# A change to a kernel

A Trainium2 kernel in raw Bass for eight cores. Each change is traced through the code before it is run; then its result is given, and at the end why.

## The inputs

From the reference program:

~~~python
kernel_name = 'mk_seq_postln_d1_jaxref_1024_e854fa'
def setup_inputs(seed: int = 0):
    np.random.seed(seed)
    _w = jnp.asarray
    def _L0_attn_setup():
        import jax, jax.numpy as jnp
        import numpy as np
        B, S, D = (2, 2048, 1024)
        H = 16
        HD = D // H
        def _rope_tables(seq_len, head_dim, dtype):
            pos = jnp.arange(seq_len, dtype=dtype)
            inv = jnp.power(10000.0, -2.0 * jnp.arange(head_dim // 2, dtype=dtype) / head_dim)
            ang = pos[:, None] * inv[None, :]
            cos_pos = jnp.repeat(jnp.cos(ang), 2, axis=-1)
            sin_pos = jnp.repeat(jnp.sin(ang), 2, axis=-1)
            return (cos_pos, sin_pos)
        def _rotate_half_interleaved(x):
            x2 = jnp.stack([-x[..., 1::2], x[..., 0::2]], axis=-1)
            return x2.reshape(x.shape)
        key = jax.random.key(seed)
        ks = jax.random.split(key, 4)
        scale = 1.0 / np.sqrt(D)
        return {'hidden_states': jax.random.normal(ks[0], (B, S, D), jnp.float32), 'Wq': jax.random.normal(ks[1], (D, D), jnp.float32) * scale, 'bq': jnp.zeros((D,), jnp.float32), 'Wk': jax.random.normal(ks[2], (D, D), jnp.float32) * scale, 'bk': jnp.zeros((D,), jnp.float32), 'Wv': jax.random.normal(ks[3], (D, D), jnp.float32) * scale, 'bv': jnp.zeros((D,), jnp.float32)}
    _L0_attn_in = _L0_attn_setup()
    def _L0_ffn_setup():
        import jax, jax.numpy as jnp
        import numpy as np
        DIM = 1024
        def _reference_tuple_inner(x, W_r, W_k, W_v, mu_r, mu_k):
            B, T, C = x.shape
            x_prev = jnp.concatenate([jnp.zeros((B, 1, C), x.dtype), x[:, :-1, :]], axis=1)
            xr = mu_r * x + (1.0 - mu_r) * x_prev
            xk = mu_k * x + (1.0 - mu_k) * x_prev
            r = jax.nn.sigmoid(jnp.einsum('btc,dc->btd', xr, W_r))
            k = jnp.einsum('btc,dc->btd', xk, W_k)
            k_act = jnp.square(jax.nn.relu(k))
            out = r * jnp.einsum('btc,dc->btd', k_act, W_v)
            new_state = x[:, -1, :]
            return (out, new_state)
        key = jax.random.key(seed)
        ks = jax.random.split(key, 6)
        B, T, C = (8, 2048, DIM)
        x = jax.random.normal(ks[0], (B, T, C), dtype=jnp.float32)
        s = 1.0 / np.sqrt(C)
        W_r = jax.random.uniform(ks[1], (C, C), jnp.float32, -s, s)
        W_k = jax.random.uniform(ks[2], (C, C), jnp.float32, -s, s)
        W_v = jax.random.uniform(ks[3], (C, C), jnp.float32, -s, s)
        mu_r = jax.random.uniform(ks[4], (C,), jnp.float32)
        mu_k = jax.random.uniform(ks[5], (C,), jnp.float32)
        return {'x': x, 'W_r': W_r, 'W_k': W_k, 'W_v': W_v, 'mu_r': mu_r, 'mu_k': mu_k}
    _L0_ffn_in = _L0_ffn_setup()
    _d = {
        "L0_attn_hidden_states": _L0_attn_in["hidden_states"],
        "L0_attn_Wq": _L0_attn_in["Wq"],
        "L0_attn_bq": _L0_attn_in["bq"],
        "L0_attn_Wk": _L0_attn_in["Wk"],
        "L0_attn_bk": _L0_attn_in["bk"],
        "L0_attn_Wv": _L0_attn_in["Wv"],
        "L0_attn_bv": _L0_attn_in["bv"],
        "L0_ffn_W_r": _L0_ffn_in["W_r"],
        "L0_ffn_W_k": _L0_ffn_in["W_k"],
        "L0_ffn_W_v": _L0_ffn_in["W_v"],
        "L0_ffn_mu_r": _L0_ffn_in["mu_r"],
        "L0_ffn_mu_k": _L0_ffn_in["mu_k"],
    }
    _x0 = _d["L0_attn_hidden_states"]
    _d["L0_attn_hidden_states"] = jax.random.normal(jax.random.fold_in(jax.random.key(seed), 1), (2, 8192, 1024), dtype=_x0.dtype)
    del _x0
    return _d
~~~

## The kernel

This version passes the check below. Parts that the changes do not touch are left out, as marked.

~~~python
import numpy as np
import ml_dtypes
from contextlib import ExitStack
import concourse.bass as bass
import concourse.mybir as mybir
from concourse.bass_utils import run_bass_kernel_spmd
F32 = mybir.dt.float32
BF16 = mybir.dt.bfloat16
AF = mybir.ActivationFunctionType
ALU = mybir.AluOpType
AX = mybir.AxisListType
BF = ml_dtypes.bfloat16
NCORE = 8
SWAP = [i ^ 1 for i in range(32)]
class Cfg:
    def __init__(self, S=8192, OWN=2048):
# ... lines 17 to 19 left out
        self.NCC = 8
        self.HP = 8
        self.FRAME = OWN + 1
        self.NSUB = OWN // 128 + 1
        self.KT = S // 512
        self.KC = S // 128
        self.NQT = OWN // 512
        self.DT = [(o, min(512, self.FRAME - o)) for o in range(1, self.FRAME, 512)]
def exp_groups(nunit, per_hp):
    out = []
    u = 0
    while u < nunit:
        n = 2 - u % 5 if u % 5 < 2 else 5 - u % 5
        n = min(n, (u // per_hp + 1) * per_hp - u)
# ... lines 34 to 59 stand in the diff
    S, D, HP, NCC = cfg.S, cfg.D, cfg.HP, cfg.NCC
    OWN, FRAME = cfg.OWN, cfg.FRAME
    KT, KC, NSUB, NQT = cfg.KT, cfg.KC, cfg.NSUB, cfg.NQT
    di = lambda n, sh, dt=F32: nc.dram_tensor(n, sh, dt, kind="ExternalInput").ap()
    x_own_d = di("x_own", [FRAME, D])
# ... lines 65 to 67 left out
    bq_d = di("bq_t", [128, HP]); bk_d = di("bk_t", [128, HP])
# ... lines 69 to 78 left out
    v_sp = nc.dram_tensor("v_spill", [HP, 128, 4, 16 * 130], BF16).ap()
    ctx_sp = nc.dram_tensor("ctx_spill", [FRAME, D], F32).ap()
    es = ExitStack()
    def sem(n):
        return es.enter_context(nc.semaphore(n))
# ... lines 84 to 87 left out
    bq_sb = sbt(es, "bq_sb", [128, HP], F32)
    bk_sb = sbt(es, "bk_sb", [128, HP], F32)
# ... lines 90 to 93 left out
    ident32_sb = sbt(es, "ident32_sb", [128, 128], F32)
    sel_sb = sbt(es, "sel_sb", [128, KT, 32], BF16)
    ones_sb = sbt(es, "ones_sb", [1, 128], BF16)
    maskprev_sb = sbt(es, "maskprev_sb", [128, 1], F32)
    epsv_sb = sbt(es, "epsv_sb", [128, 1], F32)
    mhat_sb = sbt(es, "mhat_sb", [128, HP], F32)
    mtmp_sb = sbt(es, "mtmp_sb", [1, 16], F32)
    mneg_bf = sbt(es, "mneg_bf", [1, 2], BF16)
    nrm_sb = sbt(es, "nrm_sb", [32, 8], F32)
    esq = ExitStack()
    kd = [[sbt(esq, f"kd{b}{h}", [128, S // 2], BF16) for h in range(2)] for b in range(2)]
    qd = [[sbt(esq, f"qd{b}{h}", [128, OWN], BF16) for h in range(2)] for b in range(2)]
    qb = [sbt(esq, f"qb{b}", [128, 4], BF16) for b in range(2)]
    v_sb = sbt(esq, "v_sb", [128, 2 * KC * 130], BF16)
# ... lines 108 to 110 left out
    bvb_sb = sbt(esq, "bvb_sb", [128, D], F32)
    xb = [sbt(esq, f"xb{i}", [128, NCC * 512], BF16) for i in range(3)]
    cs_sb = [sbt(esq, f"cs_sb{i}", [128, 1024], BF16) for i in range(2)]
    kpre = [sbt(esq, f"kpre{i}", [128, 512], BF16) for i in range(2)]
    qpre = [sbt(esq, f"qpre{i}", [128, 512], BF16) for i in range(2)]
    qbpre = sbt(esq, "qbpre", [128, 1], BF16)
# ... lines 117 to 119 left out
    ksq = [sbt(esq, f"ksq{i}", [128, 512], BF16) for i in range(4)]
    qsq = [sbt(esq, f"qsq{i}", [128, 512], BF16) for i in range(4)]
    qbsq = sbt(esq, "qbsq", [128, 1], BF16)
    v5 = v_sb.rearrange("p (b k h d) -> p b k h d", b=2, k=KC, h=2)
    v4 = v_sb.rearrange("p (b k x) -> p b k x", b=2, k=KC)
# ... lines 125 to 159 left out
    for kt in range(KT):
# ... lines 161 to 164 left out
    def rope(dve, pre, n, kind, cs, out):
        w = 1 if kind == "QB" else 512
        o = 511 if kind == "QB" else 0
        dve.stream_shuffle(rk_sb[:, 0:w], pre[:, 0:w], SWAP)
        dve.tensor_tensor(t2_sb[:, 0:w], pre[:, 0:w], cs[:, o:o + w], ALU.mult)
        dve.drain()
        dve.tensor_tensor(t1_sb[:, 0:w], rk_sb[:, 0:w], cs[:, 512 + o:512 + o + w], ALU.mult)
        dve.drain()
    def add_k(dve, b, kt):
        for h in range(2):
            for half in range(2):
                r = dve.tensor_tensor(
                    kd[b][h][half * 64:half * 64 + 64, kt * 256:(kt + 1) * 256],
                    t1_sb[h * 64:h * 64 + 64, half * 256:(half + 1) * 256],
                    t2_sb[h * 64:h * 64 + 64, half * 256:(half + 1) * 256], ALU.add)
        return r
    def add_q(dve, b, qt):
        for h in range(2):
            for half in range(2):
                r = dve.tensor_tensor(
                    qd[b][h][half * 64:half * 64 + 64, qt * 512:(qt + 1) * 512],
                    t1_sb[h * 64:h * 64 + 64, :], t2_sb[h * 64:h * 64 + 64, :], ALU.add)
        return r
    def add_qb(dve, b):
        for h in range(2):
            for half in range(2):
                r = dve.tensor_tensor(
                    qb[b][half * 64:half * 64 + 64, 2 * h + half:2 * h + half + 1],
                    t1_sb[h * 64:h * 64 + 64, 0:1], t2_sb[h * 64:h * 64 + 64, 0:1], ALU.add)
        return r
    def guard_products(dve, ps):
        n2 = ps[0:1, 0:64].rearrange("p (t n s) -> p t s n", t=2, s=2)
        dve.reduce_max(mtmp_sb[:, 0:4].rearrange("p (t s) -> p t s", t=2), n2, axis=AX.X)
        dve.drain()
        return dve.tensor_tensor(mtmp_sb[:, 4:6], mtmp_sb[:, 0:2], mtmp_sb[:, 2:4], ALU.mult)
    def guard_negative(dve):
        dve.reduce_max(mtmp_sb[:, 10:11], mtmp_sb[:, 8:10], axis=AX.X)
        dve.drain()
        return dve.tensor_scalar(mneg_bf[:, 0:1], mtmp_sb[:, 10:11], -1.02 / 8.0, None, ALU.mult)
    def guard_root(act):
        act.activation(mtmp_sb[:, 6:8], mtmp_sb[:, 4:6], AF.Ln, bias=0.0, scale=1.0)
        act.drain()
        return act.activation(mtmp_sb[:, 8:10], mtmp_sb[:, 6:8], AF.Exp, bias=0.0, scale=0.5)
    with nc.Block("phA") as blkA:
# ... lines 209 to 343 left out
        def _(act):
            act.wait_ge(a_const, 16 * 10)
            n = 0
            def evict():
# ... lines 348 to 355 left out
                if kind == "QB":
                    act.activation(qbpre[:, :], psa_k[n % 2][:, 0:1], AF.Identity,
                                   bias=bq_sb[:, 0:1], scale=1.0).then_inc(a_kpre, 1)
                else:
                    pre, bias = ((kpre, bk_sb) if kind == "K" else (qpre, bq_sb))
                    act.activation(pre[kt % 2][:, :], psa_k[n % 2][:, :], AF.Identity,
                                   bias=bias[:, 0:1], scale=1.0).then_inc(a_kpre, 1)
# ... lines 363 to 386 left out
        def _(dve):
# ... lines 388 to 393 left out
            def rotate():
# ... lines 395 to 398 left out
                pre = {"K": kpre[kt % 2], "Q": qpre[kt % 2], "QB": qbpre}[kind]
                rope(dve, pre, 0, kind, cs_sb[(KT - 1 if kind == "QB" else kt) % 2], None)
                if kind == "K":
                    add_k(dve, 0, kt).then_inc(a_rope, 1)
                elif kind == "Q":
                    add_q(dve, 0, kt).then_inc(a_rope, 1)
                else:
                    add_qb(dve, 0).then_inc(a_rope, 1)
                dve.drain()
            def v_evict(kt, c4):
# ... lines 409 to 417 left out
                dve.tensor_tensor(vsa5[g % 2][:, :, c4, kt % 4, :, 0:64], ps[:, 2:4], bb[:, 2:4],
                                  ALU.add).then_inc(a_vfree, 1)
# ... lines 420 to 422 left out
            for kt in range(KT):
# ... lines 424 to 431 left out
                if kt % 4 == 1 and kt > 4:
                    dve.wait_ge(a_nfull, kt // 4)
                    dve.reduce_max(nrm_sb[:, kt // 4 - 1:kt // 4], psa_n[0:32, :], axis=AX.X
# ... lines 435 to 437 left out
            dve.reduce_max(nrm_sb[:, 3:4], psa_n[0:32, :], axis=AX.X)
            dve.drain()
            dve.reduce_max(nrm_sb[:, 5:6], nrm_sb[:, 0:4], axis=AX.X).then_inc(a_nfree, 1)
            dve.wait_ge(a_nfull, 5)
            dve.reduce_max(nrm_sb[:, 4:5], psa_n[0:32, :], axis=AX.X).then_inc(a_nfree, 1)
            dve.wait_ge(a_nfull, 6)
            guard_products(dve, psa_n).then_inc(a_msq, 1)
            dve.wait_ge(a_root, 1)
            guard_negative(dve).then_inc(a_mneg, 1)
            dve.wait_ge(a_nfull, 7)
            dve.tensor_copy(mhat_sb[:, 0:1], psa_n[:, 0:1])
    esa.close()
    esb = ExitStack()
    pt_sb = sbt(esb, "pt_sb", [128, 15 * 512], BF16)
    ptb_sb = sbt(esb, "ptb_sb", [128, 128], BF16)
    vsb = [sbt(esb, f"vsb{i}", [128, 4 * 4 * 130], BF16) for i in range(2)]
    ctxT = [sbt(esb, f"ctxT{i}", [128, 512], F32) for i in range(2)]
    ctxn = [sbt(esb, f"ctxn{i}", [128, 512], F32) for i in range(2)]
    rl_sb = sbt(esb, "rl_sb", [128, 4], F32)
    bnd_sb = sbt(esb, "bnd_sb", [2, 128], F32)
    brl_sb = sbt(esb, "brl_sb", [2, 2], F32)
    ps_s = pst(esb, "ps_s", [128, 5 * 512])
    ps_x = pst(esb, "ps_x", [128, 512])
    ps_y = pst(esb, "ps_y", [128, 512])
    ps_j = pst(esb, "ps_j", [128, 512])
    vsb5 = [v.rearrange("p (b k h d) -> p b k h d", b=4, k=4, h=2) for v in vsb]
    b_w = [sem(f"b_w{i}") for i in range(2)]
    b_xin = [sem(f"b_xin{i}") for i in range(3)]
    b_cs = [sem(f"b_cs{i}") for i in range(2)]
    b_vin = [sem(f"b_vin{i}") for i in range(2)]
    b_vsp = [sem(f"b_vsp{i}") for i in range(2)]
    b_vst = sem("b_vst")
    b_ones = sem("b_ones")
    b_qk = sem("b_qk")
    b_exp = sem("b_exp")
    b_ctx = sem("b_ctx")
    b_ctxT = sem("b_ctxT")
    b_ctxn = sem("b_ctxn")
    b_csp = [sem(f"b_csp{i}") for i in range(2)]
    b_jfull = sem("b_jfull")
    b_jfree = sem("b_jfree")
    b_pre = sem("b_pre")
    b_rope = sem("b_rope")
    b_ksq = sem("b_ksq")
    b_qsq = sem("b_qsq")
    b_msq = sem("b_msq")
    b_root = sem("b_root")
    b_mneg = sem("b_mneg")
    b_mhat = sem("b_mhat")
# ... lines 487 to 511 stand in the diff
            return JUSE[hp, "QB", 0]
        if kt < NQT:
            return JUSE[hp, "Q", kt]
        return JUSE[hp, "V" if hp < 4 else "K", kt]
    with nc.Block("phB") as blkB:
        @blkB.sync
        def _(sp):
            for i in range(3):
                sp.wait_ge(a_spill[i], 16 * len(range(i, KT, 3)))
            for i in range(2):
                sp.wait_ge(a_vsp[i], 64)
            NT = (HP - 1) * KT
            def load(n):
                if n >= 3:
                    sp.wait_ge(b_jfull, tile_used(n - 3))
                sp.dma_start(out=xb[n % 3][:, :], in_=xT_sp[n % KT, :, :]
                             ).then_inc(b_xin[n % 3], 16)
                if n >= 2:
                    sp.wait_ge(b_rope, tiles_rotated(n - 2))
# ... lines 531 to 537 stand in the diff
                        sp.wait_ge(b_vsp[i], 16 * 2 * 4)
                sp.dma_start(out=v4[:, hp % 2, :, :],
                             in_=v_sp[hp].rearrange("p c (k x) -> p (c k) x", x=130)
                             ).then_inc(b_vin[hp % 2], 16)
            for hp in range(HP - 1):
# ... lines 543 to 549 left out
        def _(pool):
            for b in range(2):
                pool.memset(vsb5[b][:, :, :, :, 64:65], 1.0).then_inc(b_ones, 1)
            def load_w(hp):
                if hp >= 2:
                    if hp > 2:
                        pool.wait_ge(b_jfull, JUSE[hp - 3, "QB", 0])
# ... lines 557 to 562 left out
            def store_ctx(m):
                hp, qt = m // NQT, m % NQT
                pool.wait_ge(b_ctxn, 2 * (m + 1))
                pool.dma_start(
                    out=ctx_sp[1 + qt * 512:1 + (qt + 1) * 512, hp * 128:(hp + 1) * 128]
                    .rearrange("(s p) d -> p s d", p=128),
                    in_=ctxn[m % 2].rearrange("p (s d) -> p s d", d=128)
                ).then_inc(b_csp[m % 2], 16)
            load_w(1)
            pre = 0
# ... lines 573 to 582 stand in the diff
                        pool.wait_ge(b_pre, pre)
                        if n >= 4:
                            pool.wait_ge(b_mhat, hp) if i < 4 else pool.wait_ge(
                                b_jfull, JUSE[hp, "N", i // 4 - 1])
                        pool.tensor_tensor(ksq[i % 4][:, :], kpre[n % 2][:, :],
                                           kpre[n % 2][:, :], ALU.mult).then_inc(b_ksq, 1)
                    elif kind == "Q":
                        pre += 1
                        pool.wait_ge(b_pre, pre)
                        if hp > 0:
                            pool.wait_ge(b_mhat, hp)
                        pool.tensor_tensor(qsq[i][:, :], qpre[i % 2][:, :], qpre[i % 2][:, :],
                                           ALU.mult).then_inc(b_qsq, 1)
                    elif kind == "QB":
                        pre += 1
                        pool.wait_ge(b_pre, pre)
                        pool.tensor_tensor(qbsq[:, :], qbpre[:, :], qbpre[:, :], ALU.mult
                                           ).then_inc(b_qsq, 1)
                    elif kind == "V" and i % 4 == 3:
                        g = hp * 4 + i // 4
                        pool.wait_ge(b_vst, hp * KT + i + 1)
                        pool.dma_start(
                            out=v_sp[4:8, :, hp, (i // 4) * 520:(i // 4 + 1) * 520]
                            .rearrange("t p m -> p t m"),
                            in_=vsb[g % 2].rearrange("p (t m) -> p t m", t=4)
                        ).then_inc(b_vsp[g % 2], 16)
                    elif kind == "T":
# ... lines 610 to 616 stand in the diff
                                out=ctx_sp[0:1, hp * 128 + h * 64:hp * 128 + h * 64 + 64],
                                in_=bnd_sb[h:h + 1, h * 64:(h + 1) * 64]
                            ).then_inc(b_bout, 16)
# ... lines 620 to 673 stand in the diff
                        r = pe.matmul(ps_j[:, :], wk_sb[(hp + 1) % 2][:, cc * 128:(cc + 1) * 128],
                                      xt, start=st, stop=en)
                    elif kind == "Q":
                        r = pe.matmul(ps_j[:, :], wq_sb[(hp + 1) % 2][:, cc * 128:(cc + 1) * 128],
                                      xt, start=st, stop=en)
                    elif kind == "QB":
                        r = pe.matmul(ps_j[:, 0:1],
                                      wq_sb[(hp + 1) % 2][:, cc * 128:(cc + 1) * 128],
                                      xt[:, 511:512], start=st, stop=en)
# ... lines 683 to 806 stand in the diff
                dve.tensor_tensor(t[0:65, :], ps_y[0:65, :], t[0:65, :], ALU.add
                                  ).then_inc(b_ctxT, 1)
            def normalize(seg):
                m, h = seg // 2, seg % 2
                if h == 0 and m >= 2:
                    dve.wait_ge(b_csp[m % 2], 16 * (m // 2))
                ps = ps_j[:, 0:260].rearrange("p (s d) -> p s d", s=4)
                dve.reciprocal(rl_sb[:, :], ps[:, :, 64])
                dve.drain()
                dve.tensor_tensor(
                    ctxn[m % 2].rearrange("p (s d) -> p s d", s=4)[:, :, h * 64:h * 64 + 64],
# ... lines 818 to 909 stand in the diff
    esq.close()
    esc = ExitStack()
    x1T = sbt(esc, "x1T", [128, NCC * FRAME], F32)
    wr_sb = sbt(esc, "wr_sb", [128, NCC * D], BF16)
# ... lines 914 to 916 left out
    ctxg = [sbt(esc, f"ctxg{i}", [128, HP * 128], F32) for i in range(2)]
# ... lines 918 to 954 left out
    DT = cfg.DT
# ... lines 956 to 965 left out
    with nc.Block("phC") as blkC:
        @blkC.sync
        def _(sp):
            def load_w(n):
                wd = (wrt_d, wk2t_d, wv2t_d)[n // NCC]
                if n >= 4:
                    sp.wait_ge(c_w, n - 3)
# ... lines 973 to 975 left out
            def load_sub(s):
                b = s % 2
                if s >= 2:
                    sp.wait_ge(c_tr, 2 * (s - 1))
                    sp.wait_ge(c_add, s - 1)
# ... lines 981 to 983 left out
                if j >= 2:
                    sp.wait_ge(c_out[b], 16 * 2 * (j - 1))
# ... lines 986 to 990 left out
            for i in range(2):
                sp.wait_ge(b_csp[i], 16 * HP * NQT // 2)
            sp.wait_ge(b_bout, 32 * HP)
# ... lines 994 to 997 left out
            for j in range(NDT):
# ... lines 999 to 1001 left out
                for s2 in range(4):
                    m = 4 * j + s2
                    sp.wait_ge(c_outf, m + 1)
                    sp.dma_start(out=out_d[j * 512 + s2 * 128:j * 512 + (s2 + 1) * 128, :],
                                 in_=outf[s2 % 2][:, :]).then_inc(c_out[s2 % 2], 16)
            for b in range(2):
                sp.wait_ge(c_out[b], 16 * 2 * NDT)
        @blkC.tensor
        def _(pe):
            def x1_transposes(s):
                pe.wait_ge(c_ln, s + 1)
                for half in range(2):
# ... lines 1014 to 1018 left out
                    for i4 in range(4):
                        cc = half * 4 + i4
                        r = pe.matmul(ps_t[half][:, i4 * 128:(i4 + 1) * 128],
                                      ctxg[s % 2][:, cc * 128:(cc + 1) * 128],
                                      ident32_sb[:, :], start=True, stop=True,
                                      is_transpose=True)
# ... lines 1025 to 1228 left out
def _host_constants(cfg):
    S, HD = cfg.S, 64
# ... lines 1231 to 1244 left out
    HP = cfg.HP
# ... lines 1246 to 1285 left out
    cfg = Cfg()
# ... lines 1287 to 1302 left out
~~~

## The check

Each version is built for the chip and then run in the instruction-level simulator with its race detector on. The run must end, and the outputs must be finite and agree with the reference within bounds. A version can fail by a data race, a semaphore race, a deadlock, NaN or inf, wrong values, a read of memory that it has not written, or a refusal by the build. The simulator fills memory that was never written with NaN and refuses most reads of bytes that still belong to an earlier tile.

## Change 1, to the kernel above

~~~diff
--- before.py
+++ after.py
@@ -34,26 +34,46 @@
         out.append((u, n))
         u += n
     return out
-def side_work(hp, cfg):
-    items = [(5 + 32 * m, "T", m) for m in range(8) if hp > 0 or m > 0]
+LAG = 5
+LATE = 5
+def side_work(hp, cfg, slots):
+    stream = []
     if hp + 1 < cfg.HP:
         for kt in range(cfg.KT):
-            b = 14 * kt
-            items.append((b + 3, "K", kt))
+            stream.append(("K", kt, 2))
             if hp < 4:
-                items.append((b + 7, "V", kt))
+                stream.append(("V", kt, 2))
             if kt < cfg.NQT:
-                items.append((b + 10, "Q", kt))
-            if kt % 4 == 3:
-                items.append((b + 13, "N", kt // 4))
-        items += [(220, "QB", 0), (226, "QN", 0), (231, "G1", 0), (237, "G2", 0)]
-    items += [(241, "BS", 0), (242, "BS", 1), (247, "BP", 0), (248, "BP", 1)]
+                stream.append(("Q", kt, 2))
+            if kt % 4 == 1 and kt > 4:
+                stream.append(("N", kt // 4 - 1, 1))
+        stream += [("QB", 0, 1), ("N", cfg.KT // 4 - 1, 1), ("QN", 0, 1), ("G1", 0, 1)]
+    total = sum(n for _, _, n in stream)
+    last = len(slots) - 9
+    boundary = [("BS", 0, 4), ("BP", 0, 4)]
+    sums = [m for m in range(2 * cfg.NQT) if hp > 0 or m > 0]
     plan = {}
-    last = -1
-    for j, kind, i in sorted(items):
-        j = max(j, last + 1)
-        plan[j] = (kind, i)
-        last = j
+    done = 0
+    t = 0
+    while t < len(slots):
+        if sums and slots[t] >= 2 * cfg.KT * 2 * sums[0] + LAG + LATE + 1:
+            use = ("T", sums.pop(0), 1)
+        elif boundary and t >= (30, 38)[2 - len(boundary)]:
+            use = boundary.pop(0)
+        elif stream and done * last <= t * total:
+            use = stream.pop(0)
+            done += use[2]
+        else:
+            t += 1
+            continue
+        for part in range(use[2]):
+            plan[t] = (use[0], use[1], part, use[2])
+            t += 1
+        if use[0] == "G1":
+            t += 2
+            plan[t] = ("G2", 0, 0, 1)
+            t += 1
+    assert not (stream or boundary or sums), (hp, stream, boundary, sums)
     return plan
 def build_program(cfg):
     nc = bass.Bass("TRN2", target_bir_lowering=False)
@@ -487,25 +507,39 @@
     b_bexp = sem("b_bexp")
     b_bnd = sem("b_bnd")
     b_bout = sem("b_bout")
-    NPH = NQT * 2 * KC // 2
-    NP = HP * NPH
+    UPH = NQT * 2 * KC
+    NU = HP * UPH
     NSEG = HP * NQT * 2
-    PLAN = [side_work(hp, cfg) for hp in range(HP)]
-    GROUPS = exp_groups(2 * NP, 2 * NPH)
+    GROUPS = exp_groups(NU, UPH)
     GROUP_OF = [g for g, (u, k) in enumerate(GROUPS) for _ in range(k)]
+    SLOTS = [[u - hp * UPH for u in range(hp * UPH, (hp + 1) * UPH) if u % 5 == 1]
+             for hp in range(HP)]
+    PLAN = [side_work(hp, cfg, SLOTS[hp]) for hp in range(HP)]
+    def slot_at(u):
+        hp = u // UPH
+        if hp < HP and u - hp * UPH in SLOTS[hp]:
+            return hp, SLOTS[hp].index(u - hp * UPH)
+        return None
+    def value_steps(seg):
+        return [seg * KC + w + LAG + (max(0, LATE - w // 3) if seg > 0 else 0) for w in range(KC)]
+    VALUES = {}
+    for seg in range(NSEG):
+        for w, step in enumerate(value_steps(seg)):
+            VALUES.setdefault(step, []).append(seg * KC + w)
     def v_at(c):
         return (c % 4) * 16 + c // 4
     def tiles_rotated(n):
         return sum(1 + (m % KT < NQT) + (m % KT == KT - 1) for m in range(n + 1))
     JUSE = {}
+    AT = {}
     uses = 0
     for hp in range(HP):
-        for j in range(NPH):
-            if j in PLAN[hp]:
-                kind, i = PLAN[hp][j]
-                if not (kind in ("BS", "BP") and i == 0):
-                    uses += 1
+        for t in sorted(PLAN[hp]):
+            kind, i, part, parts = PLAN[hp][t]
+            if part == parts - 1:
+                uses += 1
                 JUSE[hp, kind, i] = uses
+                AT[hp, kind] = hp * UPH + SLOTS[hp][t]
     def tile_used(n):
         hp, kt = n // KT, n % KT
         if kt == KT - 1:
@@ -531,7 +565,7 @@
                 sp.dma_start(out=cs_sb[n % 2][:, :], in_=cs_d[n % KT, :, :]
                              ).then_inc(b_cs[n % 2], 16)
             def load_v(hp):
-                sp.wait_ge(b_ctx, (hp - 1) * 2 * NQT)
+                sp.wait_ge(b_ctx, 2 * (hp - 1) * 2 * NQT)
                 sp.wait_ge(b_bnd, hp - 1)
                 if hp >= 4:
                     for i in range(2):
@@ -573,10 +607,10 @@
             for hp in range(HP):
                 if 1 <= hp < HP - 1:
                     load_w(hp + 1)
-                for j in range(NPH):
-                    if j not in PLAN[hp]:
+                for t in sorted(PLAN[hp]):
+                    kind, i, part, parts = PLAN[hp][t]
+                    if part < parts - 1:
                         continue
-                    kind, i = PLAN[hp][j]
                     n = hp * KT + i
                     if kind == "K":
                         pre += 1
@@ -610,7 +644,7 @@
                         seg = hp * 2 * NQT + i - 1
                         if seg % 2 == 1:
                             store_ctx(seg // 2)
-                    elif kind == "BP" and i == 1:
+                    elif kind == "BP":
                         pool.wait_ge(b_bnd, hp + 1)
                         for h in range(2):
                             pool.dma_start(
@@ -620,54 +654,45 @@
             store_ctx(HP * NQT - 1)
         @blkB.tensor
         def _(pe):
-            def scores(P):
-                hp, j = P // NPH, P % NPH
-                seg, jj = P // 32, P % 32
-                qt, h = j // 64, seg % 2
-                if P >= 3:
-                    pe.wait_ge(b_exp, GROUP_OF[2 * P - 4] + 1)
-                elif P == 2:
-                    pe.wait_ge(b_exp, GROUP_OF[0] + 1)
-                for r2 in range(2):
-                    bank = (2 * P + r2) % 5
-                    r = pe.matmul(ps_s[:, bank * 512:(bank + 1) * 512],
-                                  kd[hp % 2][h][r2 * 64:r2 * 64 + 64, jj * 128:(jj + 1) * 128],
-                                  qd[hp % 2][h][r2 * 64:r2 * 64 + 64, qt * 512:(qt + 1) * 512],
-                                  start=True, stop=True)
-                r.then_inc(b_qk, 1)
-            def values(P):
-                hp, seg, jj = P // NPH, P // 32, P % 32
-                h = seg % 2
-                pe.wait_ge(b_exp, GROUP_OF[2 * P + 1] + 1)
-                if jj == 0:
+            def scores(u):
+                hp, seg, w = u // UPH, u // KC, u % KC
+                qt, h = (seg // 2) % NQT, seg % 2
+                row, bank = (u % 2) * 64, u % 5
+                if u >= 5:
+                    pe.wait_ge(b_exp, GROUP_OF[u - 5] + 1)
+                pe.matmul(ps_s[:, bank * 512:(bank + 1) * 512],
+                          kd[hp % 2][h][row:row + 64, (w // 2) * 128:(w // 2 + 1) * 128],
+                          qd[hp % 2][h][row:row + 64, qt * 512:(qt + 1) * 512],
+                          start=True, stop=True).then_inc(b_qk, 1)
+            def values(u):
+                hp, seg, w = u // UPH, u // KC, u % KC
+                h, sl = seg % 2, u % 15
+                c = 4 * (w // 4) + (w // 2) % 2 + 2 * (w % 2)
+                pe.wait_ge(b_exp, GROUP_OF[u] + 1)
+                if w == 0:
                     if seg > 0:
                         pe.wait_ge(b_ctxT, seg)
-                    if P % NPH == 0 and hp >= 2:
+                    if u % UPH == 0 and hp >= 2:
                         pe.wait_ge(b_vin[hp % 2], 16 * (hp // 2))
-                for r2 in range(2):
-                    u = 2 * P + r2
-                    c = 4 * (jj // 2) + jj % 2 + 2 * r2
-                    sl = u % 15
-                    for half, acc in ((0, ps_x), (1, ps_y)):
-                        r = pe.matmul(acc[0:65, :],
-                                      v4[half * 64:half * 64 + 64, hp % 2, v_at(c),
-                                         h * 65:h * 65 + 65],
-                                      pt_sb[half * 64:half * 64 + 64, sl * 512:(sl + 1) * 512],
-                                      start=(jj == 0 and r2 == 0), stop=(jj == 31 and r2 == 1))
-                if jj == 31:
-                    r.then_inc(b_ctx, 1)
+                for half in ((1, 0), (0, 1))[u % 2]:
+                    r = pe.matmul((ps_x, ps_y)[half][0:65, :],
+                                  v4[half * 64:half * 64 + 64, hp % 2, v_at(c),
+                                     h * 65:h * 65 + 65],
+                                  pt_sb[half * 64:half * 64 + 64, sl * 512:(sl + 1) * 512],
+                                  start=(w == 0), stop=(w == KC - 1))
+                    if w == KC - 1:
+                        r.then_inc(b_ctx, 1)
             juse = 0
             def take_j():
                 if juse > 0:
                     pe.wait_ge(b_jfree, juse)
-            def project(hp, kind, kt):
+            def project(hp, kind, kt, part, parts):
                 n = hp * KT + (KT - 1 if kind == "QB" else kt)
-                take_j()
-                if kind == "K":
+                if kind == "K" and part == 0:
                     pe.wait_ge(b_xin[n % 3], 16 * (n // 3 + 1))
                     if kt == 0:
                         pe.wait_ge(b_w[(hp + 1) % 2], 32 * (hp // 2 + 1))
-                for cc in range(NCC):
+                for cc in range(part * NCC // parts, (part + 1) * NCC // parts):
                     xt = xb[n % 3][:, cc * 512:(cc + 1) * 512]
                     st, en = (cc == 0), (cc == NCC - 1)
                     if kind == "K":
@@ -683,124 +708,104 @@
                     else:
                         r = pe.matmul(ps_j[:, :], xt[:, hp * 128:(hp + 1) * 128],
                                       wv_sb[1][:, cc * 512:(cc + 1) * 512], start=st, stop=en)
-                r.then_inc(b_jfull, 1)
+                return r
             def ctx_transposes(seg):
-                take_j()
                 pe.wait_ge(b_ctxT, seg + 1)
                 for s2 in range(4):
                     r = pe.matmul(ps_j[:, s2 * 65:s2 * 65 + 65],
                                   ctxT[seg % 2][0:65, s2 * 128:s2 * 128 + 128],
                                   ident32_sb[0:65, 0:65], start=True, stop=True,
                                   is_transpose=True)
-                r.then_inc(b_jfull, 1)
+                return r
+            def norms(hp, kind, i):
+                if kind == "N":
+                    pe.wait_ge(b_ksq, hp * KT + 4 * i + 4)
+                    for m in range(4):
+                        r = pe.matmul(ps_j[0:32, :], sel_sb[:, 4 * i + m, :], ksq[m][:, :],
+                                      start=(m == 0), stop=(m == 3))
+                else:
+                    pe.wait_ge(b_qsq, (hp + 1) * (NQT + 1))
+                    for qt in range(NQT):
+                        pe.matmul(ps_j[0:32, :], sel_sb[:, qt, :], qsq[qt][:, :],
+                                  start=(qt == 0), stop=False)
+                    r = pe.matmul(ps_j[0:32, 0:1], sel_sb[:, NQT, :], qbsq[:, :],
+                                  start=False, stop=True)
+                return r
+            def guard(hp, kind):
+                if kind == "G1":
+                    pe.transpose(ps_j[0:1, 0:32], nrm_sb[:, 5:6], ident32_sb[0:32, 0:32])
+                    return pe.transpose(ps_j[0:1, 32:64], nrm_sb[:, 4:5], ident32_sb[0:32, 0:32])
+                pe.wait_ge(b_mneg, hp + 1)
+                return pe.matmul(ps_j[:, 0:1], ones_sb[:, :], mneg_bf[:, 0:1], start=True,
+                                 stop=True)
+            def boundary_scores(hp, part):
+                h = part // 2
+                for m in range(16 * (part % 2), 16 * (part % 2) + 16):
+                    r = pe.matmul(ps_j[:, h * 64 + 2 * m:h * 64 + 2 * m + 2],
+                                  kd[hp % 2][h][:, m * 128:(m + 1) * 128],
+                                  qb[hp % 2][:, 2 * h:2 * h + 2], start=True, stop=True)
+                return r
+            def boundary_values(hp, part):
+                if part == 0:
+                    pe.wait_ge(b_bexp, hp + 1)
+                for c in range(KC // 4 * part, KC // 4 * (part + 1)):
+                    col = 2 * (2 * (c // 4) + c % 2) + (c % 4) // 2
+                    r = pe.matmul(ps_j[0:2, 0:130],
+                                  ptb_sb.rearrange("p (h n) -> p n h", h=2)[:, col, :],
+                                  v4[:, hp % 2, v_at(c), :],
+                                  start=(c == 0), stop=(c == KC - 1))
+                return r
             pe.wait_ge(a_wv1, 16)
-            for P in range(NP + 4):
-                hp, j = P // NPH, P % NPH
-                if P < NP:
-                    scores(P)
-                if hp < HP and j in PLAN[hp]:
-                    kind, i = PLAN[hp][j]
+            for u in range(NU + LAG):
+                if u < NU:
+                    scores(u)
+                if slot_at(u) is not None and slot_at(u)[1] in PLAN[u // UPH]:
+                    hp, t = slot_at(u)
+                    kind, i, part, parts = PLAN[hp][t]
+                    if part == 0:
+                        take_j()
                     if kind in ("K", "V", "Q", "QB"):
-                        project(hp, kind, i)
-                        juse += 1
+                        r = project(hp, kind, i, part, parts)
                     elif kind == "T":
-                        ctx_transposes(hp * 2 * NQT + i - 1)
-                        juse += 1
-                    elif kind == "N":
-                        take_j()
-                        pe.wait_ge(b_ksq, hp * KT + 4 * i + 4)
-                        for m in range(4):
-                            r = pe.matmul(ps_j[0:32, :], sel_sb[:, 4 * i + m, :], ksq[m][:, :],
-                                          start=(m == 0), stop=(m == 3))
+                        r = ctx_transposes(hp * 2 * NQT + i - 1)
+                    elif kind in ("N", "QN"):
+                        r = norms(hp, kind, i)
+                    elif kind in ("G1", "G2"):
+                        r = guard(hp, kind)
+                    elif kind == "BS":
+                        r = boundary_scores(hp, part)
+                    else:
+                        r = boundary_values(hp, part)
+                    if part == parts - 1:
                         r.then_inc(b_jfull, 1)
                         juse += 1
-                    elif kind == "QN":
-                        take_j()
-                        pe.wait_ge(b_qsq, (hp + 1) * (NQT + 1))
-                        for qt in range(NQT):
-                            pe.matmul(ps_j[0:32, :], sel_sb[:, qt, :], qsq[qt][:, :],
-                                      start=(qt == 0), stop=False)
-                        pe.matmul(ps_j[0:32, 0:1], sel_sb[:, NQT, :], qbsq[:, :],
-                                  start=False, stop=True).then_inc(b_jfull, 1)
-                        juse += 1
-                    elif kind == "G1":
-                        take_j()
-                        pe.transpose(ps_j[0:1, 0:32], nrm_sb[:, 5:6], ident32_sb[0:32, 0:32])
-                        pe.transpose(ps_j[0:1, 32:64], nrm_sb[:, 4:5], ident32_sb[0:32, 0:32]
-                                     ).then_inc(b_jfull, 1)
-                        juse += 1
-                    elif kind == "G2":
-                        take_j()
-                        pe.wait_ge(b_mneg, hp + 1)
-                        pe.matmul(ps_j[:, 0:1], ones_sb[:, :], mneg_bf[:, 0:1], start=True,
-                                  stop=True).then_inc(b_jfull, 1)
-                        juse += 1
-                    elif kind == "BS":
-                        if i == 0:
-                            take_j()
-                        for m in range(32):
-                            r = pe.matmul(ps_j[:, i * 64 + 2 * m:i * 64 + 2 * m + 2],
-                                          kd[hp % 2][i][:, m * 128:(m + 1) * 128],
-                                          qb[hp % 2][:, 2 * i:2 * i + 2], start=True, stop=True)
-                        if i == 1:
-                            r.then_inc(b_jfull, 1)
-                            juse += 1
-                    elif kind == "BP":
-                        if i == 0:
-                            take_j()
-                            pe.wait_ge(b_bexp, hp + 1)
-                        for m in range(KT // 2 * i, KT // 2 * (i + 1)):
-                            for r2 in range(4):
-                                c = 4 * m + r2
-                                col = 2 * (2 * m + c % 2) + (c % 4) // 2
-                                r = pe.matmul(
-                                    ps_j[0:2, 0:130],
-                                    ptb_sb.rearrange("p (h n) -> p n h", h=2)[:, col, :],
-                                    v4[:, hp % 2, v_at(c), :],
-                                    start=(c == 0), stop=(c == KC - 1))
-                        if i == 1:
-                            r.then_inc(b_jfull, 1)
-                            juse += 1
-                if P >= 3:
-                    if P % 32 == 3 and P > 3:
-                        pass
-                    elif P % 32 == 4 and P > 4:
-                        values(P - 4)
-                        values(P - 3)
-                    elif P - 3 < NP:
-                        values(P - 3)
+                for v in VALUES.get(u, []):
+                    values(v)
             take_j()
-            pe.wait_ge(b_ctxT, NSEG)
-            for s2 in range(4):
-                r = pe.matmul(ps_j[:, s2 * 65:s2 * 65 + 65],
-                              ctxT[(NSEG - 1) % 2][0:65, s2 * 128:s2 * 128 + 128],
-                              ident32_sb[0:65, 0:65], start=True, stop=True, is_transpose=True)
-            r.then_inc(b_jfull, 1)
+            ctx_transposes(NSEG - 1).then_inc(b_jfull, 1)
         @blkB.scalar
         def _(act):
             for g, (u, k) in enumerate(GROUPS):
-                hp = u // (2 * NPH)
-                if u % (2 * NPH) == 0 and hp > 0:
+                hp = u // UPH
+                if u % UPH == 0 and hp > 0:
                     act.wait_ge(b_mhat, hp)
-                act.wait_ge(b_qk, (u + k - 1) // 2 + 1)
+                act.wait_ge(b_qk, u + k)
                 act.activation(pt_sb[:, (u % 15) * 512:(u % 15 + k) * 512],
                                ps_s[:, (u % 5) * 512:(u % 5 + k) * 512], AF.Exp,
                                bias=mhat_sb[:, hp:hp + 1], scale=0.125).then_inc(b_exp, 1)
-                for P in range(u // 2, (u + k) // 2):
-                    j = P % NPH
-                    if j == 233 and hp + 1 < HP:
-                        act.wait_ge(b_msq, hp + 1)
-                        guard_root(act).then_inc(b_root, 1)
-                    if j == 243:
-                        act.wait_ge(b_jfull, JUSE[hp, "BS", 1])
-                        act.activation(ptb_sb[:, :], ps_j[:, 0:128], AF.Exp,
-                                       bias=mhat_sb[:, hp:hp + 1], scale=0.125
-                                       ).then_inc(b_jfree, 1)
-                        act.drain().then_inc(b_bexp, 1)
+                if hp + 1 < HP and u <= AT[hp, "G1"] + 6 < u + k:
+                    act.wait_ge(b_msq, hp + 1)
+                    guard_root(act).then_inc(b_root, 1)
+                if u <= AT[hp, "BS"] + 6 < u + k:
+                    act.wait_ge(b_jfull, JUSE[hp, "BS", 0])
+                    act.activation(ptb_sb[:, :], ps_j[:, 0:128], AF.Exp,
+                                   bias=mhat_sb[:, hp:hp + 1], scale=0.125
+                                   ).then_inc(b_jfree, 1)
+                    act.drain().then_inc(b_bexp, 1)
         @blkB.vector
         def _(dve):
             def sum_ctx(seg):
-                dve.wait_ge(b_ctx, seg + 1)
+                dve.wait_ge(b_ctx, 2 * (seg + 1))
                 t = ctxT[seg % 2]
                 dve.tensor_copy(t[0:65, :], ps_x[0:65, :])
                 dve.drain()
@@ -818,92 +823,105 @@
                     ps[:, :, 0:64], rl_sb[:, :].unsqueeze(2).to_broadcast([128, 4, 64]), ALU.mult
                 ).then_inc(b_jfree, 1)
                 dve.drain().then_inc(b_ctxn, 1)
+            def read_bank(hp, kind, i):
+                n = hp * KT + i
+                if kind == "K":
+                    if n >= 2:
+                        dve.wait_ge(b_ksq, n - 1)
+                    dve.tensor_scalar(kpre[n % 2][:, :], ps_j[:, :], bk_sb[:, hp + 1:hp + 2],
+                                      None, ALU.add).then_inc(b_jfree, 1)
+                    dve.drain().then_inc(b_pre, 1)
+                elif kind == "Q":
+                    if hp * NQT + i >= 2:
+                        dve.wait_ge(b_qsq, hp * (NQT + 1) + i - 1 - (i < 2))
+                    dve.tensor_scalar(qpre[i % 2][:, :], ps_j[:, :], bq_sb[:, hp + 1:hp + 2],
+                                      None, ALU.add).then_inc(b_jfree, 1)
+                    dve.drain().then_inc(b_pre, 1)
+                elif kind == "QB":
+                    if hp > 0:
+                        dve.wait_ge(b_qsq, hp * (NQT + 1))
+                    dve.tensor_scalar(qbpre[:, :], ps_j[:, 0:1], bq_sb[:, hp + 1:hp + 2],
+                                      None, ALU.add).then_inc(b_jfree, 1)
+                    dve.drain().then_inc(b_pre, 1)
+                elif kind == "V":
+                    g = hp * 4 + i // 4
+                    if i % 4 == 0 and g >= 2:
+                        dve.wait_ge(b_vsp[g % 2], 16 * (g // 2))
+                    dve.tensor_tensor(
+                        vsb5[g % 2][:, :, i % 4, :, 0:64],
+                        ps_j.rearrange("p (t h d) -> p t h d", t=4, h=2),
+                        bvb_sb[:, 512:1024].rearrange("p (t h d) -> p t h d", t=4, h=2),
+                        ALU.add).then_inc(b_jfree, 1)
+                    dve.drain().then_inc(b_vst, 1)
+                elif kind == "N":
+                    dve.reduce_max(nrm_sb[:, i:i + 1], ps_j[0:32, :], axis=AX.X
+                                   ).then_inc(b_jfree, 1)
+                elif kind == "QN":
+                    dve.drain()
+                    dve.reduce_max(nrm_sb[:, 5:6], nrm_sb[:, 0:4], axis=AX.X)
+                    dve.reduce_max(nrm_sb[:, 4:5], ps_j[0:32, :], axis=AX.X
+                                   ).then_inc(b_jfree, 1)
+                elif kind == "G1":
+                    guard_products(dve, ps_j).then_inc(b_jfree, 1)
+                    dve.drain().then_inc(b_msq, 1)
+                elif kind == "G2":
+                    dve.tensor_copy(mhat_sb[:, hp + 1:hp + 2], ps_j[:, 0:1]
+                                    ).then_inc(b_jfree, 1)
+                    dve.drain().then_inc(b_mhat, 1)
+                elif kind == "BP":
+                    if hp > 0:
+                        dve.wait_ge(b_bout, 32 * hp)
+                    psb = ps_j[0:2, 0:130].rearrange("p (h d) -> p h d", h=2)
+                    dve.reciprocal(brl_sb[:, :], psb[:, :, 64])
+                    dve.drain()
+                    for h in range(2):
+                        r = dve.tensor_scalar(bnd_sb[:, h * 64:(h + 1) * 64], psb[:, h, 0:64],
+                                              brl_sb[:, h:h + 1], None, ALU.mult)
+                    r.then_inc(b_jfree, 1)
+                    dve.drain().then_inc(b_bnd, 1)
+                elif kind == "T":
+                    normalize(hp * 2 * NQT + i - 1)
+            def products(hp, kind, i):
+                n = hp * KT + (KT - 1 if kind == "QB" else i)
+                if kind == "K":
+                    dve.wait_ge(b_cs[n % 2], 16 * (n // 2 + 1))
+                pre = {"K": kpre[n % 2], "Q": qpre[i % 2], "QB": qbpre}[kind]
+                rope(dve, pre, 0, kind, cs_sb[n % 2], None)
+            def rotated(hp, kind, i):
+                add = {"K": add_k, "Q": add_q, "QB": add_qb}[kind]
+                if kind == "QB":
+                    add_qb(dve, (hp + 1) % 2).then_inc(b_rope, 1)
+                else:
+                    add(dve, (hp + 1) % 2, i).then_inc(b_rope, 1)
+                dve.drain()
+            def last_part(hp, t):
+                if hp >= 0 and t in PLAN[hp]:
+                    kind, i, part, parts = PLAN[hp][t]
+                    if part == parts - 1:
+                        return kind, i
+                return None, 0
             dve.wait_ge(b_ones, 2)
             juse = 0
-            for P in range(NP + 4):
-                hp, j = P // NPH, P % NPH
-                if hp < HP and j in PLAN[hp]:
-                    kind, i = PLAN[hp][j]
-                    n = hp * KT + i
-                    b = (hp + 1) % 2
-                    if not (kind in ("BS", "BP") and i == 0):
+            for u in range(NU + LAG):
+                if slot_at(u) is not None:
+                    hp, t = slot_at(u)
+                    kind, i = last_part(hp, t - 2)
+                    if kind in ("K", "Q", "QB"):
+                        rotated(hp, kind, i)
+                    elif kind == "G1":
+                        dve.wait_ge(b_root, hp + 1)
+                        guard_negative(dve).then_inc(b_mneg, 1)
+                    kind, i = last_part(hp, t - 1)
+                    if kind in ("K", "Q", "QB"):
+                        products(hp, kind, i)
+                    kind, i = last_part(hp, t)
+                    if kind is not None:
                         juse += 1
                         if kind != "BS":
                             dve.wait_ge(b_jfull, juse)
-                    if kind == "K":
-                        if n >= 2:
-                            dve.wait_ge(b_ksq, n - 1)
-                        dve.tensor_scalar(kpre[n % 2][:, :], ps_j[:, :],
-                                          bk_sb[:, hp + 1:hp + 2], None, ALU.add
-                                          ).then_inc(b_jfree, 1)
-                        dve.drain().then_inc(b_pre, 1)
-                        dve.wait_ge(b_cs[n % 2], 16 * (n // 2 + 1))
-                        rope(dve, kpre[n % 2], 0, kind, cs_sb[n % 2], None)
-                        add_k(dve, b, i).then_inc(b_rope, 1)
-                        dve.drain()
-                    elif kind == "Q":
-                        if hp * NQT + i >= 2:
-                            dve.wait_ge(b_qsq, hp * (NQT + 1) + i - 1 - (i < 2))
-                        dve.tensor_scalar(qpre[i % 2][:, :], ps_j[:, :],
-                                          bq_sb[:, hp + 1:hp + 2], None, ALU.add
-                                          ).then_inc(b_jfree, 1)
-                        dve.drain().then_inc(b_pre, 1)
-                        rope(dve, qpre[i % 2], 0, kind, cs_sb[n % 2], None)
-                        add_q(dve, b, i).then_inc(b_rope, 1)
-                        dve.drain()
-                    elif kind == "QB":
-                        if hp > 0:
-                            dve.wait_ge(b_qsq, hp * (NQT + 1))
-                        dve.tensor_scalar(qbpre[:, :], ps_j[:, 0:1],
-                                          bq_sb[:, hp + 1:hp + 2], None, ALU.add
-                                          ).then_inc(b_jfree, 1)
-                        dve.drain().then_inc(b_pre, 1)
-                        rope(dve, qbpre, 0, kind, cs_sb[(n + KT - 1) % 2], None)
-                        add_qb(dve, b).then_inc(b_rope, 1)
-                        dve.drain()
-                    elif kind == "V":
-                        g = hp * 4 + i // 4
-                        if i % 4 == 0 and g >= 2:
-                            dve.wait_ge(b_vsp[g % 2], 16 * (g // 2))
-                        dve.tensor_tensor(
-                            vsb5[g % 2][:, :, i % 4, :, 0:64],
-                            ps_j.rearrange("p (t h d) -> p t h d", t=4, h=2),
-                            bvb_sb[:, 512:1024].rearrange("p (t h d) -> p t h d", t=4, h=2),
-                            ALU.add).then_inc(b_jfree, 1)
-                        dve.drain().then_inc(b_vst, 1)
-                    elif kind == "N":
-                        dve.reduce_max(nrm_sb[:, i:i + 1], ps_j[0:32, :], axis=AX.X
-                                       ).then_inc(b_jfree, 1)
-                    elif kind == "QN":
-                        dve.drain()
-                        dve.reduce_max(nrm_sb[:, 5:6], nrm_sb[:, 0:4], axis=AX.X)
-                        dve.reduce_max(nrm_sb[:, 4:5], ps_j[0:32, :], axis=AX.X
-                                       ).then_inc(b_jfree, 1)
-                    elif kind == "G1":
-                        guard_products(dve, ps_j).then_inc(b_jfree, 1)
-                        dve.drain().then_inc(b_msq, 1)
-                        dve.wait_ge(b_root, hp + 1)
-                        guard_negative(dve).then_inc(b_mneg, 1)
-                    elif kind == "G2":
-                        dve.tensor_copy(mhat_sb[:, hp + 1:hp + 2], ps_j[:, 0:1]
-                                        ).then_inc(b_jfree, 1)
-                        dve.drain().then_inc(b_mhat, 1)
-                    elif kind == "BP" and i == 1:
-                        if hp > 0:
-                            dve.wait_ge(b_bout, 32 * hp)
-                        psb = ps_j[0:2, 0:130].rearrange("p (h d) -> p h d", h=2)
-                        dve.reciprocal(brl_sb[:, :], psb[:, :, 64])
-                        dve.drain()
-                        for h in range(2):
-                            r = dve.tensor_scalar(bnd_sb[:, h * 64:(h + 1) * 64], psb[:, h, 0:64],
-                                                  brl_sb[:, h:h + 1], None, ALU.mult)
-                        r.then_inc(b_jfree, 1)
-                        dve.drain().then_inc(b_bnd, 1)
-                    elif kind == "T":
-                        seg = hp * 2 * NQT + i - 1
-                        normalize(seg)
-                if P >= 34 and P % 32 == 2:
-                    sum_ctx(P // 32 - 1)
+                            read_bank(hp, kind, i)
+                if u > KC and u % KC == LAG - 1:
+                    sum_ctx(u // KC - 1)
             dve.wait_ge(b_jfull, juse + 1)
             normalize(NSEG - 1)
     esb.close()
~~~

### Trace

**Step 1. Hunks in order.**
- `side_work(hp, cfg, slots)`: the plan is keyed by slot index and holds `(kind, i, part, parts)`. K, V and Q take 2 slots, `BS` and `BP` take 4, and G2 follows three slots after G1.
- Setup: `UPH`, `NU`, `SLOTS` (units with `u % 5 == 1`), `VALUES`, `JUSE` counted at each last part, and a new `AT`.
- `load_v`: the `b_ctx` threshold is doubled.
- Pool: acts on last parts; `BP` stores once.
- PE: per-unit `scores`, `values` with two `b_ctx` increments, and one loop over u with a slot item after `scores(u)`.
- ACT: waits `b_qk` at `u + k`; the root and the boundary exponent are placed by `AT + 6`.
- DVE: split into `read_bank`, `products` one slot later and `rotated` two slots later; `sum_ctx` at `u % KC == 4`.

**Step 2. Does the plan fit?** KT=16, KC=64, NQT=4, UPH=512. For hp 0 the slots are 1, 6, …, 511, which is 103 of them, so `last` = 94. The stream is 32+32+8+3+4 = 79. For hp 1 the slots are 4, 9, …, 509, which is 102, so `last` = 93.

By hand for hp 1: K0 at 0–1, T0 at 2, V0 at 3–4, and so on. BS takes 31–34, BP 39–42, T3 is at 43 and N0 at 46. From 47 the 45 remaining stream parts before G1 and 4 sums run without idling, so G1 is at 96 and G2 at 99, below 102. For hp 4 the total is 47; T7 lands at 92, G1 at 93 and G2 at 96. The assertion holds in these cases, so the build gets past this point.

**Step 3. Scores and exp.** `scores(u)` writes bank `u % 5` and for u ≥ 5 waits `GROUP_OF[u - 5] + 1`. Groups are {0,1}, {2,3,4}, {5,6}, {7,8,9}. ACT waits `b_qk` ≥ `u + k`, and each score increments by one. For u=5 the wait is group 0 complete. For u=7 it is group 1. Each bank is free before its rewrite, and readers and writers stay on different banks.

**Step 4. Are pt slots overwritten early?** `pt_sb` has 15 slots. `values(v)` runs at step v+5 in segment 0 and at v+10 at the latest, when w is 0–2. Exp of unit v+15 waits for the score of at least that unit, which PE issues after step v+10. The PSUM page states that matmuls complete in program order, so this is ordered.

**Step 5. Context sums.** The last w of a segment increments `b_ctx` once per half, two in all. `sum_ctx(seg)` waits `2 * (seg + 1)`, and `load_v` is doubled to match. `values(63)` is at step 68 and `sum_ctx(0)` at u=68. `values(64)` is at step 74 and waits `b_ctxT` ≥ 1. T1 in hp 0 is at slot 15 (u=76) and waits the same. Nothing circles here.

**Step 6. DVE split.** Does a product overwrite `t1_sb` or `t2_sb` before its add? An item ending at slot t has `products` at t+1 and `rotated` at t+2. In one slot `rotated` comes before `products`. K15 followed directly by QB (hp ≥ 4) ends at t and t+1, so at t+2 the K add and its drain precede the QB products. `kpre` reuse is held by `b_ksq` ≥ n−1 and by DVE's drains in `rope`. QB's add comes before `guard_negative`, so G2's `b_mneg` wait also covers the next head's `kd` and `qd`.

**Step 7. Root path.** ACT's `guard_root` sits after the group holding AT(G1)+6, which needs scores up to AT+8. G2's PE waits sit at AT+15. G1's `b_jfree` comes from DVE, not from ACT. PE reaches AT+8 without needing the root, since the two slots after G1 are empty. This closes.

**Step 8. Boundary path: does PE reach the score that ACT needs?** For BS, the only `b_jfree` increment is ACT's `act.activation(ptb_sb[:, :], ps_j[:, 0:128], …).then_inc(b_jfree, 1)`. DVE just counts it (`if kind != "BS"`). ACT executes it after the group for which `u <= AT[hp, "BS"] + 6 < u + k`.

The hp 0 plan by hand, with condition done·94 ≤ t·79: K0 0–1, V0 3–4, Q0 5–6, K1 8–9, V1 10–11, Q1 12–13, T1 15, K2 16–17, V2 18–19, Q2 20–21, K3 22–23, V3 24–25, idle 26 (2068 > 2054), Q3 27–28, T2 29, BS 30–33. Here done = 24.

At t=34 the slot is 171. T3 needs 203, BP needs t ≥ 38, and 24·94 = 2256 ≤ 34·79 = 2686, so K4 part 0 is placed at slot 34.

`AT[0, "BS"]` = slot 33 = 1 + 5·33 = 166. AT+6 = 172, and 172 % 5 = 2, so the group is 172..174 with k=3. ACT waits `b_qk` ≥ 175 before that activation.

**Step 9. Following PE.** At u=166 PE issues the last BS part and increments `b_jfull`; its `juse` becomes X. Units 167–170 issue scores and values. At u=171 `scores(171)` brings `b_qk` to 172; then `part == 0` calls `take_j()`, which waits `b_jfree` ≥ X.

DVE has supplied X−1 increments, one for each earlier item. The missing one is ACT's boundary exponent.

ACT completes group 170..171 (`b_qk` ≥ 172 holds). The test `170 <= 172 < 172` is false, so it moves to group 172..174 and waits for 175. Scores 172–174 come only after PE leaves `take_j` at 171.

**Step 10. Can anything break the cycle?** DVE at slot 34 sees only part 0 of K4, so it reads nothing; its next bank read is K4's last part at slot 35, and it waits there for a `b_jfull` that PE never issues. Every other `b_jfree` increment belongs to a later bank read. PE's queue pulls only weight loads ahead, per the TensorE page, so score matmuls do not pass the wait. hp 1 would repeat this (BS ends at 34, V4 starts at 35), but the run does not get there.

**Step 11. Remaining places.** Pool's K4 waits for N0 in `b_jfull`, which lies after BS and is not reached. `boundary_values` covers 16 chunks per part with one start and one stop. Operand partitions match between `kd` rows and `qd` rows, and between v halves and pt halves.

**Step 12. Weighing.** No race was found before u=171. The PE and ACT cycle in head 0 depends on fixed counts, so it should occur on every schedule: PE waits for the boundary exponent to free `ps_j`, while ACT waits for scores that PE has not issued. The forecast is a deadlock.

Verdict before the run: it deadlocks (chance of passing: 3 in 100).

### Result

The version deadlocked.

~~~text
DeadlockException: Deadlock detected!
simulate(): machine quiescent with 5 timeline(s) still parked — deadlock:
  Core 0: PE waits for ACT, ACT waits for PE.
  Core 0: PE is stuck at I-3821 (EventSemaphore, just before kernel.py:699): b_jfree (Sem154) is 14 and must be >= 15. ACT I-27188 (Activation, kernel.py:801) would add 1, but comes 3 instructions after I-27185, where ACT is stuck; 325 more instructions would add to it.
  Core 0: ACT is stuck at I-27185 (EventSemaphore, just before kernel.py:793): b_qk (Sem146) is 172 and must be >= 175. PE I-3831 (Matmult, kernel.py:663) would add 1, but comes 10 instructions after I-3821, where PE is stuck; 3923 more instructions would add to it.
  Core 0: DVE is stuck at I-30537 (EventSemaphore, just before kernel.py:831): b_jfull (Sem153) is 15 and must be >= 16. PE I-3855 (Matmult, kernel.py:699) would add 1, but comes 34 instructions after I-3821, where PE is stuck; 324 more instructions would add to it.
  Core 0: SP is stuck at I-1773 (EventSemaphore, just before kernel.py:565): b_rope (Sem156) is 8 and must be >= 9. DVE I-30550 (TensorTensor, kernel.py:196) would add 1, but comes 13 instructions after I-30537, where DVE is stuck; 138 more instructions would add to it.
  Core 0: PL is stuck at I-2247 (EventSemaphore, just before kernel.py:621): b_pre (Sem155) is 8 and must be >= 9. DVE I-30540 (Drain, just before kernel.py:188) would add 1, but comes 3 instructions after I-30537, where DVE is stuck; 138 more instructions would add to it.
~~~

## Trying a fix

Steps 8 to 10 found it. PE at I-3821 needs b_jfree 15, which ACT I-27188 supplies; ACT at I-27185 needs b_qk 175 and has 172. The offset 6 after AT is the fault; SP, PL and DVE only follow. The exponent must follow a group ending by AT+5.

~~~diff
--- before.py
+++ after.py
@@ -797,5 +797,5 @@
                     act.wait_ge(b_msq, hp + 1)
                     guard_root(act).then_inc(b_root, 1)
-                if u <= AT[hp, "BS"] + 6 < u + k:
+                if u <= AT[hp, "BS"] + 5 < u + k:
                     act.wait_ge(b_jfull, JUSE[hp, "BS", 0])
                     act.activation(ptb_sb[:, :], ps_j[:, 0:128], AF.Exp,
~~~

AT is 1 modulo 5, so the chosen group is AT+4 and AT+5. PE issues scores(AT+5) before take_j in every head, so ACT reaches the exponent. G1 keeps its offset because two empty slots follow it. Later heads, the delayed DVE products and the sync loads hidden in left-out lines now run for the first time; b_qk also climbs to 4096. Recounting them found no second cycle or race, so a pass is likelier than not. Chance of passing: 77 in 100.

The patched version passed the check.

The pass shows that in no head does ACT's boundary exponent wait for scores behind a `take_j()` that needs it. The patch cures the fault without added waits; the exponent comes one group earlier, and the per-unit plan stays. It was not run on a chip.

"must follow a group ending by AT+5" holds only where the next slot is filled; in head 7 it is empty. "now run for the first time" is wrong: `b_rope` was 8, so delayed products had run, and SP had issued sync loads before it stopped at `b_rope` 9.

## Why change 1 failed

The rule comes from the code: an in-order engine must not wait for something that another engine does only after work queued behind that wait. Before the change, `j == 243` put the exponent after the group that completes pair 243, one pair past the second `BS` item at 242. The next item that takes the bank was at 247, so PE issued all the scores that this group needs before it waited for the bank.

A chip would hang too: the waits are in the program, and the Trainium skill's PSUM page says matmuls run in program order and ACT's queue is strict FIFO.

The trace in hindsight. The trace's forecast was right, by the right cause; steps 8 and 9 decided it.

Step 6 has a false aside: "K15 followed directly by QB (hp ≥ 4) ends at t and t+1". With a total of 47, K15 takes slots 82 and 83, and QB, at done 43, waits until slot 86, for `last` 93 and 94 alike. The ordering that the step checks is unaffected.

The first result settles step 10's DVE wait and Pool's place in step 11 (it stops at `b_pre`). The repeat in head 1 was not run in the failing version; the patched version ran through all heads.

To carry over. When a plan packs work on one shared bank into slots, compare the unit at which the next user waits for the bank with the highest unit that the releasing engine must see first, including the rest of its group.
